# LSTM residual kernel: output gate split into two PSUM banks, input weights repacked, PE filler work moved into spare columns

A Trainium2 kernel in raw Bass, reviewed for correctness before it was run.

## The reference

~~~python
import numpy as np
import jax
import jax.numpy as jnp
def _softmax(x, axis=-1):
    return jax.nn.softmax(x, axis=axis)
def _gelu(x):
    return jax.nn.gelu(x, approximate=True)
def _silu(x):
    return jax.nn.silu(x)
def _sigmoid(x):
    return jax.nn.sigmoid(x)
def _layernorm(x, axis=-1, eps=1e-05):
    m = jnp.mean(x, axis=axis, keepdims=True)
    v = jnp.var(x, axis=axis, keepdims=True)
    return (x - m) / jnp.sqrt(v + eps)
def _scatter_add(tgt, idx, src, axis=0):
    return tgt.at[idx].add(src)
def _segment_sum(src, seg, n):
    return jax.ops.segment_sum(src, seg, n)
kernel_name = 'mk_cond_resid_d1_seqx_r4_6d75ab'
def setup_inputs(seed: int=0):
    np.random.seed(seed)
    _w = jnp.asarray
    def _rec_inputs():
        import jax
        import jax.numpy as jnp
        _rk = jax.random.key(seed)
        x = -0.000125 + 0.9999 * jax.random.normal(jax.random.fold_in(_rk, 1), (4, 512, 256), jnp.float32)
        _lenS = 512 - jax.random.randint(jax.random.fold_in(_rk, 7), (4,), 0, max(1, 512 // 4) + 1, jnp.int32)
        _lenS2 = 512 - jax.random.randint(jax.random.fold_in(_rk, 8), (4,), 0, max(1, 512 // 4) + 1, jnp.int32)
        cond_1024 = -0.00493535 + 1.00056 * jax.random.normal(jax.random.fold_in(_rk, 11), (4, 256), jnp.float32)
        return (x, cond_1024)
    x, cond_1024 = _rec_inputs()
    def _L0_cond_setup():
        import jax, jax.numpy as jnp
        import numpy as np
        D = 256
        H = 256
        N = 64
        T = 128
        def _lstm(x, h0, Wx, Wh, b):
            xW = jnp.einsum('ntd,dk->tnk', x, Wx) + b
            c0 = jnp.zeros_like(h0)
            Hdim = h0.shape[1]
            def step(carry, xw_t):
                prev_h, prev_c = carry
                a = xw_t + prev_h @ Wh
                i = jax.nn.sigmoid(a[:, 0:Hdim])
                f = jax.nn.sigmoid(a[:, Hdim:2 * Hdim])
                o = jax.nn.sigmoid(a[:, 2 * Hdim:3 * Hdim])
                g = jnp.tanh(a[:, 3 * Hdim:4 * Hdim])
                next_c = f * prev_c + i * g
                next_h = o * jnp.tanh(next_c)
                return ((next_h, next_c), next_h)
            _, hs = jax.lax.scan(step, (h0, c0), xW)
            return jnp.transpose(hs, (1, 0, 2))
        key = jax.random.key(seed)
        k1, k2, k3, k4 = jax.random.split(key, 4)
        x = jax.random.normal(k1, (N, T, D), dtype=jnp.float32)
        h0 = jax.random.normal(k2, (N, H), dtype=jnp.float32)
        Wx = jax.random.normal(k3, (D, 4 * H), dtype=jnp.float32) / np.sqrt(D)
        Wh = jax.random.normal(k4, (H, 4 * H), dtype=jnp.float32) / np.sqrt(H)
        b = jnp.zeros((4 * H,), dtype=jnp.float32)
        return {'x': x, 'h0': h0, 'Wx': Wx, 'Wh': Wh, 'b': b}
    _L0_cond_all = _L0_cond_setup()
    _L0_cond_in = {k: v for k, v in _L0_cond_all.items() if k in ('Wx', 'Wh', 'b')}
    del _L0_cond_all
    return {'x': x, 'cond_1024': cond_1024, 'L0_cond_Wx': _L0_cond_in['Wx'], 'L0_cond_Wh': _L0_cond_in['Wh'], 'L0_cond_b': _L0_cond_in['b']}
def reference(x, cond_1024, L0_cond_Wx, L0_cond_Wh, L0_cond_b):
    import jax
    import jax.numpy as jnp
    def _L0_cond_ref(x, h0, Wx, Wh, b):
        import jax, jax.numpy as jnp
        import numpy as np
        D = 256
        H = 256
        N = 64
        T = 128
        def _lstm(x, h0, Wx, Wh, b):
            xW = jnp.einsum('ntd,dk->tnk', x, Wx) + b
            c0 = jnp.zeros_like(h0)
            Hdim = h0.shape[1]
            def step(carry, xw_t):
                prev_h, prev_c = carry
                a = xw_t + prev_h @ Wh
                i = jax.nn.sigmoid(a[:, 0:Hdim])
                f = jax.nn.sigmoid(a[:, Hdim:2 * Hdim])
                o = jax.nn.sigmoid(a[:, 2 * Hdim:3 * Hdim])
                g = jnp.tanh(a[:, 3 * Hdim:4 * Hdim])
                next_c = f * prev_c + i * g
                next_h = o * jnp.tanh(next_c)
                return ((next_h, next_c), next_h)
            _, hs = jax.lax.scan(step, (h0, c0), xW)
            return jnp.transpose(hs, (1, 0, 2))
        return _lstm(x, h0, Wx, Wh, b)
    x = x + _L0_cond_ref(x, cond_1024, L0_cond_Wx, L0_cond_Wh, L0_cond_b)
    return x
_drawn_inputs = setup_inputs
def setup_inputs(seed=0):
    import zlib
    import numpy as np
    out = dict(_drawn_inputs(seed))
    spreads = {'L0_cond_b': (0.0, 0.1)}
    factors = {}
    for name, (base, spread) in spreads.items():
        noise = np.random.default_rng([zlib.crc32(name.encode()), seed]).standard_normal(out[name].shape)
        drawn = base * np.exp(spread * noise) if base else spread * noise
        out[name] = jnp.asarray(drawn.astype(out[name].dtype))
    for name, factor in factors.items():
        out[name] = (out[name] * factor).astype(out[name].dtype)
    return out
~~~

## The kernel before

This version passed the check below.

~~~python
import concourse.bass as bass
from concourse import mybir
from contextlib import ExitStack
def lstm_residual_kernel(nc: bass.Bass, x: bass.AP, cond: bass.AP, w_x: bass.AP, w_h: bass.AP, bias: bass.AP,
                         out: bass.AP):
    f32 = mybir.dt.float32
    ACT = mybir.ActivationFunctionType
    ALU = mybir.AluOpType
    N, T, D = x.shape
    Q, M, R = 4, 2, 32
    QD = M * R
    STEPS = R // N
    SET = STEPS // 2
    SETS = STEPS // SET
    SC = SET * N
    I, F, O, G = range(4)
    NG = w_h.shape[1] // D
    GC = NG * QD
    BF, BA, BB, BO = range(4)
    AB = (BA, BB)
    PARTS = (((F, 0), (F, 1)), ((I, 0), (G, 0)), ((I, 1), (G, 1)), ((O, 0), (O, 1)))
    CHUNKS = T // STEPS
    DMA = 16
    K = 3
    ctx = ExitStack()
    with ctx:
        def sb(name, shape):
            return ctx.enter_context(nc.sbuf_tensor(name, shape, f32))
        def ps(name, shape):
            return ctx.enter_context(nc.psum_tensor(name, shape, f32))
        def sem(name):
            return ctx.enter_context(nc.semaphore(name))
        wx = sb("wx", [128, M, NG * D])
        wh = sb("wh", [128, M, NG * D])
        bias_rows = sb("bias_rows", [128, NG, QD])
        ident = sb("ident", [128, 128])
        h0_rows = sb("h0_rows", [128, QD])
        table_probe = sb("table_probe", [128, 2])
        h0_units = sb("h0_units", [128, QD])
        x_next = sb("x_next", [128, QD])
        x_units = sb("x_units", [128, QD])
        x_cur = sb("x_cur", [128, M, R])
        x_here = sb("x_here", [128, QD])
        x_part_units = sb("x_part_units", [128, GC])
        tanh_f = sb("tanh_f", [128, M, N])
        tanh_o = sb("tanh_o", [128, M, N])
        half_d = sb("half_d", [128, M, N])
        scan_both = sb("scan_both", [128, M, 2 * (K * N + 1)])
        scan_pairs = scan_both[:].rearrange("p m (g c) -> p m g c", g=2)
        scan_add = [scan_both[:, m, 0:K * N] for m in range(M)]
        scan_mult = [scan_both[:, m, K * N:2 * K * N] for m in range(M)]
        cell = sb("cell", [128, M, N, K])
        h_ring = sb("h_ring", [128, M, SET, N])
        h_units = sb("h_units", [128, M, STEPS, N])
        h_rows = sb("h_rows", [128, QD])
        y_rows = sb("y_rows", [128, QD])
        gates = [ps(f"gates{k}", [128, 512]) for k in range(len(PARTS))]
        x_acc = ps("x_acc", [128, 512])
        unread = ps("unread", [128, 512])
        tanh_c = [ps(f"tanh_c_bank{m}", [128, 512])[:, 0:N] for m in range(M)]
        wx_loaded = [sem(f"wx_loaded{b}") for b in range(M)]
        wh_loaded = [sem(f"wh_loaded{b}") for b in range(M)]
        bias_loaded = sem("bias_loaded")
        bias_made = sem("bias_made")
        h0_loaded = sem("h0_loaded")
        zeroed = sem("zeroed")
        ident_zeroed = sem("ident_zeroed")
        ident_made = sem("ident_made")
        wx_made = sem("wx_made")
        wh_made = sem("wh_made")
        h0_turned = sem("h0_turned")
        x_next_loaded = sem("x_next_loaded")
        x_turned = sem("x_turned")
        x_copied = sem("x_copied")
        x_acc_done = sem("x_acc_done")
        x_part_turned = sem("x_part_turned")
        h_copied = sem("h_copied")
        x_here_loaded = sem("x_here_loaded")
        h_turned_back = sem("h_turned_back")
        y_made = sem("y_made")
        y_stored = sem("y_stored")
        gates_done = [sem(f"gates_done{k}") for k in range(len(PARTS))]
        tanh_f_done = sem("tanh_f_done")
        tanh_ig_done = [sem(f"tanh_ig_done{m}") for m in range(M)]
        kept_done = sem("kept_done")
        forgotten = sem("forgotten")
        cell_done = [sem(f"cell_done{m}") for m in range(M)]
        tanh_done = [sem(f"tanh_done{m}") for m in range(M)]
        h_done = [sem(f"h_done{m}") for m in range(M)]
        block = ctx.enter_context(nc.Block())
        def group(t, k):
            at = t % SET * N
            return gates[k][:, 0:2 * SC].rearrange("p (g c) -> p g c", g=2)[:, :, at:at + N]
        def x_quadrant(ap, t0, q):
            return ap[:, bass.ds(t0, STEPS), q * QD:(q + 1) * QD].rearrange("n t c -> t n c")
        @block.sync
        def _(sp):
            def load_weights(made, w, loaded):
                for b in range(M):
                    for q in range(Q):
                        at = q * QD + b * R
                        sp.dma_start(made[q * R:(q + 1) * R, b, :], w[at:at + R, :]).then_inc(loaded[b], DMA)
            load_weights(wx, w_x, wx_loaded)
            for q in range(Q):
                sp.dma_start(x_next[q * R:(q + 1) * R, :], x_quadrant(x, 0, q)).then_inc(x_next_loaded, DMA)
            load_weights(wh, w_h, wh_loaded)
            def load_next(chunk):
                sp.wait_ge(x_turned, chunk)
                for q in range(Q):
                    sp.dma_start(x_next[q * R:(q + 1) * R, :],
                                 x_quadrant(x, chunk * STEPS, q)).then_inc(x_next_loaded, DMA)
            def load_here(chunk):
                for q in range(Q):
                    sp.dma_start(x_here[q * R:(q + 1) * R, :],
                                 x_quadrant(x, chunk * STEPS, q)).then_inc(x_here_loaded, DMA)
            def store(chunk):
                sp.wait_ge(y_made, chunk + 1)
                for q in range(Q):
                    sp.dma_start(x_quadrant(out, chunk * STEPS, q),
                                 y_rows[q * R:(q + 1) * R, :]).then_inc(y_stored, DMA)
                sp.wait_ge(y_stored, (chunk + 1) * (Q * DMA))
            load_next(1)
            load_here(0)
            with sp.Fori(0, CHUNKS - 2) as k:
                load_next(k + 2)
                store(k)
                load_here(k + 1)
            store(CHUNKS - 2)
            load_here(CHUNKS - 1)
            store(CHUNKS - 1)
        @block.gpsimd
        def _(pool):
            nc.gpsimd.memset(ident[:], 0.0).then_inc(ident_zeroed, 1)
            pool.wait_ge(ident_zeroed, 1)
            nc.gpsimd.affine_select(out=ident[:], in_=ident[:], compare_op=ALU.not_equal, fill=1.0, base=0,
                                    pattern=[[-1, 128]], channel_multiplier=1).then_inc(ident_made, 1)
        @block.scalar
        def _(act):
            for q in range(Q):
                act.dma_start(bias_rows[q * R:(q + 1) * R, :, :],
                              bias.rearrange("(g q c) -> q g c", g=NG, q=Q)[q:q + 1, :, :].broadcast_to(
                                  [R, NG, QD])).then_inc(bias_loaded, DMA)
            act.wait_ge(zeroed, 1)
            for q in range(Q):
                act.dma_start(h0_rows[q * R:q * R + N, :], cond[:, q * QD:(q + 1) * QD]).then_inc(h0_loaded, DMA)
            nc.scalar.activation(table_probe[:, 1:2], table_probe[:, 0:1], ACT.Tanh)
            act.wait_ge(zeroed, 2)
            def copy_x(s):
                x_set = x_units[:].rearrange("p (b c) -> p b c", b=M)[:, :, s * SC:(s + 1) * SC]
                nc.scalar.activation(x_cur[:, :, 0:SC], x_set, ACT.Copy).then_inc(x_copied, 1)
            def step(chunk, t, ahead):
                now = chunk * STEPS + (t + 1)
                act.wait_ge(gates_done[BF], now)
                nc.scalar.activation(tanh_f[:], group(t, BF), ACT.Tanh).then_inc(tanh_f_done, 1)
                for m in range(M):
                    act.wait_ge(gates_done[AB[m]], now)
                    ig = scan_pairs[:, m, 0:2, 1:1 + K * (N - 1) + 1:K]
                    nc.scalar.activation(ig, group(t, AB[m]), ACT.Tanh).then_inc(tanh_ig_done[m], 1)
                act.wait_ge(gates_done[BO], now)
                nc.scalar.activation(tanh_o[:], group(t, BO), ACT.Tanh)
                for m in range(M):
                    act.wait_ge(cell_done[m], now)
                    nc.scalar.activation(tanh_c[m], cell[:, m, :, K - 1], ACT.Tanh, scale=0.5).then_inc(tanh_done[m], 1)
                nc.scalar.activation(half_d[:], cell[:, :, :, K - 1], ACT.Copy, scale=0.5).then_inc(kept_done, 1)
                act.wait_ge(h_done[1], now + 1)
                nc.scalar.activation(h_units[:, :, t, :], h_ring[:, :, t % SET, :], ACT.Copy).then_inc(h_copied, 1)
                if ahead and t % SET == SET - 1:
                    act.wait_ge(x_acc_done, chunk * SETS + (t // SET + 2))
                    if t < SET:
                        act.wait_ge(x_turned, chunk + 2)
                    copy_x(t // SET)
            act.wait_ge(x_turned, 1)
            copy_x(0)
            act.wait_ge(x_acc_done, 1)
            copy_x(1)
            with act.Fori(0, CHUNKS - 1) as k:
                for t in range(STEPS):
                    step(k, t, True)
            for t in range(STEPS):
                step(CHUNKS - 1, t, False)
        @block.vector
        def _(dve):
            def scale_weights(w, b, factor, loaded):
                dve.wait_ge(loaded[b], Q * DMA)
                if factor != 1.0:
                    nc.vector.tensor_scalar(w[:, b, G * D:], w[:, b, G * D:], factor, None, ALU.mult)
                return nc.vector.tensor_scalar(w[:, b, 0:G * D], w[:, b, 0:G * D], 0.5 * factor, None, ALU.mult)
            nc.vector.memset(table_probe[:], 0.0)
            nc.vector.memset(h0_rows[:], 0.0).then_inc(zeroed, 1)
            nc.vector.memset(half_d[:], 0.0)
            nc.vector.memset(x_cur[:], 0.0)
            nc.vector.memset(h_ring[:], 0.0)
            for m in range(M):
                nc.vector.memset(scan_mult[m][:, 0:K * N:K], 0.0)
                nc.vector.memset(scan_mult[m][:, 1:K * N:K], 1.0)
                nc.vector.memset(scan_add[m][:, 0:K * N:K], 1.0)
            nc.vector.memset(h_units[:], 0.0).then_inc(zeroed, 1)
            dve.wait_ge(bias_loaded, Q * DMA)
            nc.vector.tensor_scalar(bias_rows[:, 0:G, :], bias_rows[:, 0:G, :], 0.5, None, ALU.mult).then_inc(bias_made, 1)
            dve.wait_ge(x_next_loaded, Q * DMA)
            nc.vector.transpose(x_units[:], x_next[:]).then_inc(x_turned, 1)
            for b in range(M):
                scale_weights(wx, b, 1.0, wx_loaded).then_inc(wx_made, 1)
            dve.wait_ge(h0_loaded, Q * DMA)
            nc.vector.transpose(h0_units[:], h0_rows[:]).then_inc(h0_turned, 1)
            dve.wait_ge(h0_turned, 1)
            for m in range(M):
                nc.vector.tensor_scalar(h_ring[:, m, SET - 1, :], h0_units[:, m * R:m * R + N],
                                        2.0, None, ALU.mult).then_inc(h_done[m], 1)
            def turn_x_part(s):
                dve.wait_ge(x_acc_done, s + 1)
                nc.vector.transpose(x_part_units[:], x_acc[:, 0:GC]).then_inc(x_part_turned, 1)
            turn_x_part(0)
            for b in range(M):
                scale_weights(wh, b, 0.5, wh_loaded).then_inc(wh_made, 1)
            def turn_back(chunk):
                dve.wait_ge(h_copied, chunk * STEPS + STEPS)
                nc.vector.transpose(h_rows[:], h_units[:].rearrange("p m t n -> p (m t n)")).then_inc(h_turned_back, 1)
            def residual(chunk):
                dve.wait_ge(h_turned_back, chunk + 1)
                dve.wait_ge(x_here_loaded, (chunk + 1) * (Q * DMA))
                nc.vector.scalar_tensor_tensor(out=y_rows[:], in0=h_rows[:], scalar=0.5, in1=x_here[:],
                                               op0=ALU.mult, op1=ALU.add).then_inc(y_made, 1)
            def step(chunk, t, first, ahead):
                now = chunk * STEPS + (t + 1)
                if not first and t == 0:
                    turn_back(chunk - 1)
                if not first and t == 2:
                    residual(chunk - 1)
                if ahead and t == 1:
                    dve.wait_ge(x_copied, chunk * SETS + 2)
                    dve.wait_ge(x_next_loaded, (chunk + 2) * (Q * DMA))
                    nc.vector.transpose(x_units[:], x_next[:]).then_inc(x_turned, 1)
                if t == SET - 1 or ahead and t == STEPS - 1:
                    turn_x_part(chunk * SETS + (t // SET + 1))
                def forget():
                    dve.wait_ge(tanh_f_done, now)
                    nc.vector.scalar_tensor_tensor(out=scan_both[:, :, K - 1:K * N:K], in0=tanh_f[:], scalar=1.0,
                                                   in1=half_d[:], op0=ALU.add, op1=ALU.mult).then_inc(forgotten, 1)
                def update(m):
                    if m == 0:
                        dve.wait_ge(forgotten, now)
                    dve.wait_ge(tanh_ig_done[m], now)
                    nc.vector.tensor_tensor_scan(cell[:, m, :, :].rearrange("p n k -> p (n k)"), scan_mult[m], scan_add[m],
                                                 0.0, ALU.mult, ALU.add).then_inc(cell_done[m], 1)
                def hidden(m):
                    dve.wait_ge(tanh_done[m], now)
                    nc.vector.scalar_tensor_tensor(out=h_ring[:, m, t % SET, :], in0=tanh_o[:, m, :], scalar=1.0,
                                                   in1=tanh_c[m], op0=ALU.add,
                                                   op1=ALU.mult).then_inc(h_done[m], 1)
                forget()
                update(0)
                update(1)
                hidden(0)
                hidden(1)
            for t in range(STEPS):
                step(0, t, True, True)
            with dve.Fori(1, CHUNKS - 1) as k:
                for t in range(STEPS):
                    step(k, t, False, True)
            for t in range(STEPS):
                step(CHUNKS - 1, t, False, False)
            turn_back(CHUNKS - 1)
            residual(CHUNKS - 1)
        @block.tensor
        def _(pe):
            def bias_part():
                for q in range(Q):
                    nc.tensor.matmul(x_acc[q * R:(q + 1) * R, 0:GC], ident[:, q * R:(q + 1) * R],
                                     bias_rows[:].rearrange("p g c -> p (g c)"), start=True, stop=False,
                                     tile_position=(0, q * R), skip_group_check=True)
            def x_product(b):
                for q in range(Q):
                    last = nc.tensor.matmul(x_acc[q * R:(q + 1) * R, 0:GC], x_cur[:, b, :],
                                            wx[:, b, :].rearrange("p (g q c) -> p g q c", g=NG, q=Q)[:, :, q, :],
                                            start=False, stop=b == M - 1, tile_position=(0, q * R), skip_group_check=True)
                return last
            def keep_busy(columns):
                nc.tensor.matmul(unread[0:R, 0:columns], ident[:, 0:R], wx[:, 0, 0:columns], start=True, stop=True,
                                 tile_position=(0, 0), skip_group_check=True)
            def inject(k):
                (gate0, m0), (gate1, m1) = PARTS[k]
                gap = (gate1 - gate0) * M + (m1 - m0)
                both = x_part_units[:].rearrange("p (g c) -> p g c", c=R)[:, gate0 * M + m0:gate0 * M + m0 + gap + 1:gap, 0:SC]
                for q in range(Q):
                    nc.tensor.matmul(gates[k][q * R:(q + 1) * R, 0:2 * SC].rearrange("p (g c) -> p g c", g=2),
                                     ident[:, q * R:(q + 1) * R], both, start=True, stop=False,
                                     tile_position=(0, q * R), skip_group_check=True)
            def step(s, t, ahead):
                now = s * SET + (t + 1)
                def recur(b, k, parts=(0, 1)):
                    for g in parts:
                        gate, m = PARTS[k][g]
                        for q in range(Q):
                            at = gate * D + q * QD + m * R
                            last = nc.tensor.matmul(group(t, k)[q * R:(q + 1) * R, g, :], wh[:, b, at:at + R],
                                                    h_ring[:, b, (t - 1) % SET, :], start=False, stop=b == M - 1,
                                                    tile_position=(0, q * R), skip_group_check=True)
                    return last
                pe.wait_ge(h_done[0], now)
                recur(0, BF)
                recur(0, BA)
                pe.wait_ge(h_done[1], now)
                recur(1, BF).then_inc(gates_done[BF], 1)
                recur(1, BA).then_inc(gates_done[BA], 1)
                recur(0, BB)
                recur(1, BB).then_inc(gates_done[BB], 1)
                if t == 0:
                    inject(BO)
                recur(0, BO)
                recur(1, BO).then_inc(gates_done[BO], 1)
                if ahead:
                    if t == 0:
                        pe.wait_ge(x_part_turned, s + 1)
                        bias_part()
                    if t == 1:
                        pe.wait_ge(x_copied, s + 2)
                        x_product(0)
                    if t == 2:
                        x_product(1).then_inc(x_acc_done, 1)
                    if t == SET - 1:
                        keep_busy(GC)
                        pe.wait_ge(tanh_ig_done[1], now)
                        pe.wait_ge(x_part_turned, s + 2)
                        for k in (BF, BA, BB):
                            inject(k)
            pe.wait_ge(ident_made, 1)
            pe.wait_ge(bias_made, 1)
            bias_part()
            pe.wait_ge(wx_made, M)
            pe.wait_ge(x_copied, 1)
            x_product(0)
            x_product(1).then_inc(x_acc_done, 1)
            pe.wait_ge(x_part_turned, 1)
            for k in (BF, BA, BB):
                inject(k)
            pe.wait_ge(wh_made, M)
            with pe.Fori(0, CHUNKS * SETS - 1) as k:
                for t in range(SET):
                    step(k, t, True)
            for t in range(SET):
                step(CHUNKS * SETS - 1, t, False)
_INS = ['x', 'cond_1024', 'L0_cond_Wx', 'L0_cond_Wh', 'L0_cond_b']
def kernel(**inputs):
    import numpy as _np
    import concourse.bacc as _bacc
    from concourse import mybir as _mybir
    from concourse.bass_utils import run_bass_kernel_spmd as _run
    nc = _bacc.Bacc("TRN2", target_bir_lowering=False, num_devices=1)
    arrays, args = {}, []
    for name in _INS:
        a = _np.ascontiguousarray(inputs[name])
        arrays[f"in_{name}_dram"] = a
        args.append(nc.dram_tensor(f"in_{name}_dram", a.shape, _mybir.dt.from_np(a.dtype), kind="ExternalInput").ap())
    shape = inputs["x"].shape
    args.append(nc.dram_tensor("out_dram", shape, _mybir.dt.float32, kind="ExternalOutput").ap())
    lstm_residual_kernel(nc, *args)
    r = _run(nc, [arrays], core_ids=[0])
    return r.results[0]["out_dram"]
~~~

## The change

The change shortens the per-step chain. Each half of the output gate gets its own PSUM bank and its own semaphore, so ScalarE can start on half 0 while TensorE still accumulates half 1. `wx` is repacked at load into `[128, M, Q, NG, QD]`, so that each `x_product` matmul streams a contiguous moving operand. The two output-gate banks use up all eight, so the separate `unread` bank goes. The matmuls that keep TensorE's clock up now add zeros into unused columns of the `x_acc` bank, and they run in every step of the PE loop.

~~~diff
--- before.py
+++ after.py
@@ -15,11 +15,11 @@
     SC = SET * N
     I, F, O, G = range(4)
     NG = w_h.shape[1] // D
     GC = NG * QD
-    BF, BA, BB, BO = range(4)
+    BF, BA, BB = range(3)
     AB = (BA, BB)
-    PARTS = (((F, 0), (F, 1)), ((I, 0), (G, 0)), ((I, 1), (G, 1)), ((O, 0), (O, 1)))
+    PARTS = (((F, 0), (F, 1)), ((I, 0), (G, 0)), ((I, 1), (G, 1)))
     CHUNKS = T // STEPS
     DMA = 16
     K = 3
     ctx = ExitStack()
@@ -29,12 +29,14 @@
         def ps(name, shape):
             return ctx.enter_context(nc.psum_tensor(name, shape, f32))
         def sem(name):
             return ctx.enter_context(nc.semaphore(name))
-        wx = sb("wx", [128, M, NG * D])
+        wx_raw = sb("wx_raw", [128, M, NG * D])
+        wx = sb("wx", [128, M, Q, NG, QD])
         wh = sb("wh", [128, M, NG * D])
         bias_rows = sb("bias_rows", [128, NG, QD])
         ident = sb("ident", [128, 128])
+        zeros = sb("zeros", [128, R])
         h0_rows = sb("h0_rows", [128, QD])
         table_probe = sb("table_probe", [128, 2])
         h0_units = sb("h0_units", [128, QD])
         x_next = sb("x_next", [128, QD])
@@ -53,11 +55,11 @@
         h_ring = sb("h_ring", [128, M, SET, N])
         h_units = sb("h_units", [128, M, STEPS, N])
         h_rows = sb("h_rows", [128, QD])
         y_rows = sb("y_rows", [128, QD])
-        gates = [ps(f"gates{k}", [128, 512]) for k in range(len(PARTS))]
+        gates = [ps(f"gates{k}", [128, 512]) for k in (BF, BA, BB)]
+        o_units = [ps(f"o_units{m}", [128, 512]) for m in range(M)]
         x_acc = ps("x_acc", [128, 512])
-        unread = ps("unread", [128, 512])
         tanh_c = [ps(f"tanh_c_bank{m}", [128, 512])[:, 0:N] for m in range(M)]
         wx_loaded = [sem(f"wx_loaded{b}") for b in range(M)]
         wh_loaded = [sem(f"wh_loaded{b}") for b in range(M)]
         bias_loaded = sem("bias_loaded")
@@ -78,9 +80,10 @@
         x_here_loaded = sem("x_here_loaded")
         h_turned_back = sem("h_turned_back")
         y_made = sem("y_made")
         y_stored = sem("y_stored")
-        gates_done = [sem(f"gates_done{k}") for k in range(len(PARTS))]
+        gates_done = [sem(f"gates_done{k}") for k in (BF, BA, BB)]
+        o_done = [sem(f"o_done{m}") for m in range(M)]
         tanh_f_done = sem("tanh_f_done")
         tanh_ig_done = [sem(f"tanh_ig_done{m}") for m in range(M)]
         kept_done = sem("kept_done")
         forgotten = sem("forgotten")
@@ -99,9 +102,9 @@
                 for b in range(M):
                     for q in range(Q):
                         at = q * QD + b * R
                         sp.dma_start(made[q * R:(q + 1) * R, b, :], w[at:at + R, :]).then_inc(loaded[b], DMA)
-            load_weights(wx, w_x, wx_loaded)
+            load_weights(wx_raw, w_x, wx_loaded)
             for q in range(Q):
                 sp.dma_start(x_next[q * R:(q + 1) * R, :], x_quadrant(x, 0, q)).then_inc(x_next_loaded, DMA)
             load_weights(wh, w_h, wh_loaded)
             def load_next(chunk):
@@ -155,11 +158,11 @@
                 for m in range(M):
                     act.wait_ge(gates_done[AB[m]], now)
                     ig = scan_pairs[:, m, 0:2, 1:1 + K * (N - 1) + 1:K]
                     nc.scalar.activation(ig, group(t, AB[m]), ACT.Tanh).then_inc(tanh_ig_done[m], 1)
-                act.wait_ge(gates_done[BO], now)
-                nc.scalar.activation(tanh_o[:], group(t, BO), ACT.Tanh)
                 for m in range(M):
+                    act.wait_ge(o_done[m], now)
+                    nc.scalar.activation(tanh_o[:, m, :], o_units[m][:, t % SET * N:(t % SET + 1) * N], ACT.Tanh)
                     act.wait_ge(cell_done[m], now)
                     nc.scalar.activation(tanh_c[m], cell[:, m, :, K - 1], ACT.Tanh, scale=0.5).then_inc(tanh_done[m], 1)
                 nc.scalar.activation(half_d[:], cell[:, :, :, K - 1], ACT.Copy, scale=0.5).then_inc(kept_done, 1)
                 act.wait_ge(h_done[1], now + 1)
@@ -188,8 +191,9 @@
             nc.vector.memset(table_probe[:], 0.0)
             nc.vector.memset(h0_rows[:], 0.0).then_inc(zeroed, 1)
             nc.vector.memset(half_d[:], 0.0)
             nc.vector.memset(x_cur[:], 0.0)
+            nc.vector.memset(zeros[:], 0.0)
             nc.vector.memset(h_ring[:], 0.0)
             for m in range(M):
                 nc.vector.memset(scan_mult[m][:, 0:K * N:K], 0.0)
                 nc.vector.memset(scan_mult[m][:, 1:K * N:K], 1.0)
@@ -199,9 +203,14 @@
             nc.vector.tensor_scalar(bias_rows[:, 0:G, :], bias_rows[:, 0:G, :], 0.5, None, ALU.mult).then_inc(bias_made, 1)
             dve.wait_ge(x_next_loaded, Q * DMA)
             nc.vector.transpose(x_units[:], x_next[:]).then_inc(x_turned, 1)
             for b in range(M):
-                scale_weights(wx, b, 1.0, wx_loaded).then_inc(wx_made, 1)
+                dve.wait_ge(wx_loaded[b], Q * DMA)
+                for gate in (I, F, O, G):
+                    last = nc.vector.tensor_scalar(wx[:, b, :, gate, :],
+                                                   wx_raw[:, b, gate * D:(gate + 1) * D].rearrange("p (q c) -> p q c", q=Q),
+                                                   1.0 if gate == G else 0.5, None, ALU.mult)
+                last.then_inc(wx_made, 1)
             dve.wait_ge(h0_loaded, Q * DMA)
             nc.vector.transpose(h0_units[:], h0_rows[:]).then_inc(h0_turned, 1)
             dve.wait_ge(h0_turned, 1)
             for m in range(M):
@@ -271,14 +280,20 @@
                                      tile_position=(0, q * R), skip_group_check=True)
             def x_product(b):
                 for q in range(Q):
                     last = nc.tensor.matmul(x_acc[q * R:(q + 1) * R, 0:GC], x_cur[:, b, :],
-                                            wx[:, b, :].rearrange("p (g q c) -> p g q c", g=NG, q=Q)[:, :, q, :],
+                                            wx[:, b, q, :, :].rearrange("p g c -> p (g c)"),
                                             start=False, stop=b == M - 1, tile_position=(0, q * R), skip_group_check=True)
                 return last
             def keep_busy(columns):
-                nc.tensor.matmul(unread[0:R, 0:columns], ident[:, 0:R], wx[:, 0, 0:columns], start=True, stop=True,
-                                 tile_position=(0, 0), skip_group_check=True)
+                nc.tensor.matmul(x_acc[0:R, GC:GC + columns], zeros[:], bias_rows[:].rearrange("p g c -> p (g c)")[:, 0:columns],
+                                 start=False, stop=True, tile_position=(0, 0), skip_group_check=True)
+            def inject_o(m):
+                at = (O * M + m) * R
+                for q in range(Q):
+                    nc.tensor.matmul(o_units[m][q * R:(q + 1) * R, 0:SC], ident[:, q * R:(q + 1) * R],
+                                     x_part_units[:, at:at + SC], start=True, stop=False,
+                                     tile_position=(0, q * R), skip_group_check=True)
             def inject(k):
                 (gate0, m0), (gate1, m1) = PARTS[k]
                 gap = (gate1 - gate0) * M + (m1 - m0)
                 both = x_part_units[:].rearrange("p (g c) -> p g c", c=R)[:, gate0 * M + m0:gate0 * M + m0 + gap + 1:gap, 0:SC]
@@ -287,16 +302,18 @@
                                      ident[:, q * R:(q + 1) * R], both, start=True, stop=False,
                                      tile_position=(0, q * R), skip_group_check=True)
             def step(s, t, ahead):
                 now = s * SET + (t + 1)
-                def recur(b, k, parts=(0, 1)):
-                    for g in parts:
-                        gate, m = PARTS[k][g]
-                        for q in range(Q):
-                            at = gate * D + q * QD + m * R
-                            last = nc.tensor.matmul(group(t, k)[q * R:(q + 1) * R, g, :], wh[:, b, at:at + R],
-                                                    h_ring[:, b, (t - 1) % SET, :], start=False, stop=b == M - 1,
-                                                    tile_position=(0, q * R), skip_group_check=True)
+                def add(b, bank_columns, gate, m):
+                    for q in range(Q):
+                        at = gate * D + q * QD + m * R
+                        last = nc.tensor.matmul(bank_columns[q * R:(q + 1) * R, :], wh[:, b, at:at + R],
+                                                h_ring[:, b, (t - 1) % SET, :], start=False, stop=b == M - 1,
+                                                tile_position=(0, q * R), skip_group_check=True)
+                    return last
+                def recur(b, k):
+                    for g, (gate, m) in enumerate(PARTS[k]):
+                        last = add(b, group(t, k)[:, g, :], gate, m)
                     return last
                 pe.wait_ge(h_done[0], now)
                 recur(0, BF)
                 recur(0, BA)
@@ -305,11 +322,14 @@
                 recur(1, BA).then_inc(gates_done[BA], 1)
                 recur(0, BB)
                 recur(1, BB).then_inc(gates_done[BB], 1)
                 if t == 0:
-                    inject(BO)
-                recur(0, BO)
-                recur(1, BO).then_inc(gates_done[BO], 1)
+                    for m in range(M):
+                        inject_o(m)
+                for m in range(M):
+                    for b in range(M):
+                        last = add(b, o_units[m][:, t * N:(t + 1) * N], O, m)
+                    last.then_inc(o_done[m], 1)
                 if ahead:
                     if t == 0:
                         pe.wait_ge(x_part_turned, s + 1)
                         bias_part()
@@ -317,12 +337,14 @@
                         pe.wait_ge(x_copied, s + 2)
                         x_product(0)
                     if t == 2:
                         x_product(1).then_inc(x_acc_done, 1)
-                    if t == SET - 1:
-                        keep_busy(GC)
+                    if t < SET - 1:
+                        keep_busy(64)
+                    else:
+                        pe.wait_ge(x_part_turned, s + 2)
+                        keep_busy(96)
                         pe.wait_ge(tanh_ig_done[1], now)
-                        pe.wait_ge(x_part_turned, s + 2)
                         for k in (BF, BA, BB):
                             inject(k)
             pe.wait_ge(ident_made, 1)
             pe.wait_ge(bias_made, 1)
~~~

## The check

The check is the build for the chip, then a run in the instruction-level simulator with its race detector on. The run must end, and the outputs must be finite and agree with the reference within bounds. The ways it can end:

A. it passes
B. a data race: two accesses to the same memory (SBUF, PSUM or DRAM) that nothing orders, a PSUM bank conflict among them
C. a semaphore race: a wait that different increments can meet, or an increment or clear that is not ordered with a wait and can change what the wait sees
D. deadlock or hang: instructions wait on each other for ever, whether the build finds the cycle, the simulator stops, or the run times out
E. NaN or inf turns up in an output or on the way
F. wrong values: finite, but they differ from the reference by more than the check allows
G. a read of memory that was never written or still holds another tile's data, or an access out of bounds
H. the build refuses the kernel: no space, an operand or instruction that the hardware rules do not allow, or a check of the builder such as low-precision accumulation
I. the chip stops the program with an error

## The review, before the run

Constants: N=4, STEPS=8, SET=4, SC=16, GC=256, CHUNKS=64. PSUM use is three gate banks, two `o_units`, one `x_acc` and two `tanh_c`, which makes eight, so it fits.

**x_acc (highest risk).** This bank now has two kinds of PE writer: the real product in columns 0:256 and `keep_busy` in `x_acc[0:R, GC:GC+columns]`. VectorE reads the bank with `nc.vector.transpose(x_part_units[:], x_acc[:, 0:GC])`. The columns are disjoint, but the bank and quadrant 0 are shared. The Trainium skill's PSUM page says that two engines on one bank and quadrant collide even at different addresses, so ordering is needed per bank. Per trip of the PE loop:

- t=0: `pe.wait_ge(x_part_turned, s + 1)` comes before `bias_part()` and `keep_busy(64)`. The previous transpose is over. Safe.
- t=1: no transpose can start, because `x_acc_done` has not advanced. Safe.
- t=3: `pe.wait_ge(x_part_turned, s + 2)` now stands before `keep_busy(96)`. Safe.
- t=2: `x_product(1).then_inc(x_acc_done, 1)` is issued first. Then `if t < SET - 1: keep_busy(64)` is true and writes the same bank.

The t=2 case with s=0: the increment takes `x_acc_done` from 1 to 2. VectorE at its t=3 calls `turn_x_part(1)`, which waits for exactly `x_acc_done >= 2` and reads all 128 partitions of the bank. The filler matmul comes after that increment in PE order, so the wait does not cover it.

VectorE's earlier waits do not help. `hidden(1)` of step 2 follows `tanh_done[1]`, which follows `o_done[1]`, and that too is incremented before the filler. On the other side, PE first waits for `x_part_turned` 2 at t=3, after the t=2 filler. The matmul and the transpose are therefore unordered in both directions.

The overlap is also plausible in time. `x_product(1)` is four 256-column fp32 matmuls, so VectorE may well be waiting on `x_acc_done` already and start its read just as the filler runs. The old code sent its filler to `unread`, so no such pair existed.

**Filler values.** `zeros` is memset on VectorE before the instruction that increments `bias_made`, on which PE waits. `bias_rows` is loaded on all 128 partitions. `bias_part` with `start=True` clears the written-bits of the bank, so the first `start=False` filler overwrites with 0. No NaN arises, and those columns are never read.

**o_units.** `inject_o` and `add` run after both `h_done` waits. `h_done[1]` follows `tanh_done[1]`, which follows ScalarE's reads of both banks in the previous step. ScalarE reads `o_units[0]` while PE writes `o_units[1]`: different banks. PE column `t*N` equals ScalarE's `t % SET * N`. `o_done[m]` rises once per step and is waited at `now`. Safe.

**tanh_o.** Half m is written before `tanh_done[m]` and read by `hidden(m)`. The rewrite in the next step waits on `o_done`, which is behind both `h_done` waits. Safe.

**x_part_units.** `inject_o` reads columns `(O*M+m)*R`, which is the block layout that the transpose leaves. The next overwrite waits for the `x_acc_done` of t=2, after `inject_o` at t=0. Safe.

**wx.** Four `tensor_scalar` writes per b cover all gates, with 0.5 for I, F, O and 1.0 for G as before. Only the last increments `wx_made`. The unchanged `wh` scaling uses the same in-order pattern and passed. `wx[:, b, q, :, :]` flattens to (g c), matching `bias_rows`.

**Deadlock.** The earlier `x_part_turned` wait at t=3 needs only PE work of t=2. `turn_x_part` precedes `forget()` in VectorE's step, so there is no cycle.

**gates.** Order is unchanged: `inject` still waits for `tanh_ig_done[1]`, after which all three banks have been read.

The place that deserves the least trust is `keep_busy(64)` at t=2. It can pass only if the detector ignores bank sharing between disjoint columns.

Chances: A 12%, B 80%, C 1%, D 1%, E 1%, F 2%, G 1%, H 1%, I 1%.

Forecast: B.

## The result

The version failed with a data race.

~~~text
PsumBankConflict: PSUM bank conflict (core 0): DVE READ(x_acc) and the earlier PE WRITE(x_acc) both use PSUM bank 5, partitions 0-31, and nothing orders them: the earlier instruction is PE instruction #239 and engine DVE is only synchronized with PE instructions through #238. Two engines may not access one 2048-byte PSUM bank within the same 32-partition quadrant at the same time, reads included and whether or not their bytes overlap (here partitions 0-31 on PE and 0-127 on DVE): the bank is one single-ported RAM per partition and the hardware does not arbitrate. On trn2 the NEFF runs to completion and NRT reports TRAINIUM_NC_ERROR_TYPE_PSUM_COLLISION (NRT_EXEC_COMPLETED_WITH_ERR, code 1004), a colliding read can return corrupted data and a colliding Activation or DVE write is mostly dropped; measured for every pairing of a PE write, an Activation read or write and a DVE read or write in one block, clean across quadrants and across banks. Order the two with a semaphore wait, or put them on different banks. (neuron-cc's scheduler fences such pairs, in a pass concourse does not run; Tile serializes the accesses to each PSUM bank.)
Prior Instruction I-1166 :  PE Matmult out=[dt.float32@x_acc_set+256:[[512, 32], [1, 64]]] in=[dt.float32@bias_rows_set:[[256, 128], [1, 64]], dt.float32@zeros_set:[[32, 128], [1, 32]]] start_tensor_calc=False stop_tensor_calc=True tile_size=(128, 32) tile_position=(0, 0) 
Current Instruction I-594 : DVE StreamTranspose wait:S[x_acc_done]>=2 out=[dt.float32@x_part_units_set:[[256, 128], [1, 256]]] in=[dt.float32@x_acc_set:[[512, 128], [1, 256]]]  update:S[x_part_turned]++1
~~~

## The repair

A later version passed the same check. Against the failing version:

~~~diff
--- before.py
+++ after.py
@@ -332,15 +332,16 @@
                 if ahead:
                     if t == 0:
                         pe.wait_ge(x_part_turned, s + 1)
+                    if t < SET - 1:
+                        keep_busy(64)
+                    if t == 0:
                         bias_part()
                     if t == 1:
                         pe.wait_ge(x_copied, s + 2)
                         x_product(0)
                     if t == 2:
                         x_product(1).then_inc(x_acc_done, 1)
-                    if t < SET - 1:
-                        keep_busy(64)
-                    else:
+                    if t == SET - 1:
                         pe.wait_ge(x_part_turned, s + 2)
                         keep_busy(96)
                         pe.wait_ge(tanh_ig_done[1], now)
~~~

## Which parts matter

Each of these was run through the same check:

- only the part of the repair at lines 335 to 335 (from `bias_part()`) of the failing version: failed with a data race, as before
- only the part of the repair at lines 341 to 343 (from `if t < SET - 1:`) of the failing version: passed the check

## Why

**The fault.** These lines in the PE step cause it:

- `x_product(1).then_inc(x_acc_done, 1)` runs at t=2.
- `if t < SET - 1:` and `keep_busy(64)` come straight after it. The new `keep_busy` writes `x_acc[0:R, GC:GC+columns]`, which is the `x_acc` bank, partitions 0-31, columns 256 to 319.

The reader is VectorE's `nc.vector.transpose(x_part_units[:], x_acc[:, 0:GC])`, which reads the same bank on all 128 partitions. Its latest guard against PE is `dve.wait_ge(x_acc_done, s + 1)`. The increment that meets this wait is issued before the filler, so the wait covers the product and not the filler. The columns are disjoint, but the conflict is judged by bank and 32-partition quadrant.

**Counting it out.** The message's numbers match a count of PE matmuls from 1.

- Prelude: `bias_part` 4, two `x_product` 8, three `inject` 12. Total 24.
- Recurrence per step: 48 for the three gate banks and 16 for the output gate, so 64.
- Trip s=0, t=0: 64, plus 8 for `inject_o`, 4 for `bias_part`, 1 filler. Running total 101.
- t=1: 64 + 4 + 1. Running total 170.
- t=2: 64 + 4 gives 238, the last matmul of `x_product(1)`. The filler is 239.

The message says the earlier instruction is #239 and that DVE is synchronized only through #238. The reader carries `wait:S[x_acc_done]>=2`. That is `turn_x_part(1)`, which VectorE calls at t=3 of chunk 0, before `forget()`. The write's `[1, 64]` at `x_acc_set+256` is `keep_busy(64)`.

No later edge closes the gap. PE waits for `x_part_turned` at `s + 2` only at t=3, after the filler. Every trip of the PE loop has the same order. The checker stopped at the first.

The t=0 and t=1 fillers are ordered by the code. At t=0, `pe.wait_ge(x_part_turned, s + 1)` stands before the filler, so the previous transpose is over. The next transpose needs the t=2 increment, which comes later in PE order than both fillers. The `keep_busy(96)` at t=3 follows the wait for `s + 2`, and the next transpose needs an increment from the following trip.

**The repair.** The part at lines 341 to 343 replaces `if t < SET - 1:` / `keep_busy(64)` / `else:` by `if t == SET - 1:`. This removes the late filler, and alone it passes. It also leaves no filler at all at t=0 to t=2.

The part at line 335 puts `keep_busy(64)` ahead of `bias_part()` and the products. Alone it fails with a data race, as before, because the late filler is still there. Its role is to give the fillers back in an ordered place: at t=2 the filler now precedes `x_product(1)`, so the `x_acc_done` increment covers it.

This cures the race rather than silencing the check. The Trainium skill's PSUM page states that matmuls complete in program order, so the increment on the last product matmul also means the filler is done.

**What stays open.** Moving only the t=2 filler, with the t=0 and t=1 fillers left late, was not run. The code suggests that it would pass. Nothing shown says what the fillers are worth in time.

## On a chip

Yes, whenever the filler and the transpose overlap in time. The Trainium skill's PSUM page says that a TensorE write and a VectorE read of one bank and quadrant are not arbitrated even at disjoint columns: the run ends with status 1004 and the read can return wrong data, which here would go through `x_part_units` into the gates. How often the two overlap on a chip is not shown.

## The review in hindsight

The review chose B and named the exact pair. The deciding step was to treat `x_acc` as a whole bank instead of by columns, and then to place the filler against the increment step by step within a trip: "The filler matmul comes after that increment in PE order, so the wait does not cover it." It also looked for a second edge through `o_done` and `tanh_done`, and for one in the other direction through `x_part_turned`, and showed that neither covers the filler. Its s=0 case with `x_acc_done >= 2` is the one the tool reported. It cleared the fillers at t=0, t=1 and t=3, and the repair keeps fillers at all of those steps, though at t=0 and t=1 in an earlier place. No real flaw stands out.

## What to carry to other kernels

When scratch or filler work is moved into the spare columns of a PSUM bank that is in use, it inherits every ordering duty of that bank, because conflicts go by bank and 32-partition quadrant and not by bytes. For each access of another engine to the bank, find the semaphore increment it waits for and check that no matmul into the same bank and quadrant is issued after that increment and before the wait that the access releases. Placing the filler ahead of the matmul that carries the increment lets the existing semaphore cover it against that access; check too that it stands after the wait for the previous access, and that its start flag does not clear the written-bits of an accumulation group still open in the bank.
